# A change to a kernel

A Trainium2 kernel in Tile. Each change is traced through the code before it is run; then its result is given, and at the end why.

## The inputs

From the reference program:

~~~python
kernel_name = 'mk_sandwich_d2_jaxref_r8_7ec8b8'
~~~

The reference program's inputs, by name, type and shape:

~~~text
L0_attn_x: float32 [16, 256, 128]
L0_attn_in_proj_w: float32 [128, 512]
L0_attn_conv_w: float32 [256, 4]
L0_attn_conv_b: float32 [256]
L0_attn_x_proj_w: float32 [256, 40]
L0_attn_dt_proj_w: float32 [8, 256]
L0_attn_dt_proj_b: float32 [256]
L0_attn_A_log: float32 [256, 16]
L0_attn_D_param: float32 [256]
L0_attn_out_proj_w: float32 [256, 128]
L0_ffn_wq: float32 [128, 128]
L0_ffn_bq: float32 [128]
L0_ffn_wk: float32 [128, 128]
L0_ffn_bk: float32 [128]
L0_ffn_wv: float32 [128, 128]
L0_ffn_bv: float32 [128]
L0_ffn_wo: float32 [128, 128]
L0_ffn_bo: float32 [128]
L0_ffn_ln1_g: float32 [128]
L0_ffn_ln1_b: float32 [128]
L0_ffn_ln2_g: float32 [128]
L0_ffn_ln2_b: float32 [128]
L0_ffn_wr: float32 [128, 8]
L0_ffn_w1: float32 [8, 128, 512]
L0_ffn_b1: float32 [8, 512]
L0_ffn_w2: float32 [8, 512, 128]
L0_ffn_b2: float32 [8, 128]
L1_attn_W_qkv: float32 [128, 384]
L1_attn_b_qkv: float32 [384]
L1_attn_W_out: float32 [128, 128]
L1_attn_b_out: float32 [128]
L1_ffn_wqkv: float32 [2, 128, 1536]
L1_ffn_q_scale: float32 [2, 64]
L1_ffn_k_scale: float32 [2, 64]
L1_ffn_wo: float32 [2, 512, 128]
L1_ffn_ln_g: float32 [2, 128]
L1_ffn_ln_b: float32 [2, 128]
L1_ffn_w1: float32 [2, 128, 682]
L1_ffn_b1: float32 [2, 682]
L1_ffn_w2: float32 [2, 341, 128]
L1_ffn_b2: float32 [2, 128]
~~~

## The kernel

This version passes the check below. Parts that the changes do not touch are left out, as marked.

~~~python
from contextlib import ExitStack
import numpy as np
import concourse.bass as bass
import concourse.tile as tile
from concourse import mybir
from concourse._compat import with_exitstack
F32 = mybir.dt.float32
F32R = mybir.dt.float32r
BF16 = mybir.dt.bfloat16
I32 = mybir.dt.int32
AF = mybir.ActivationFunctionType
ALU = mybir.AluOpType
AX = mybir.AxisListType
PSUM = bass.MemoryType.PSUM
EPS = 1e-5
def host_constants():
    c = {}
    p = np.arange(128)
    sel8 = np.zeros((128, 8, 128), np.float32)
    for gi in range(8):
        for col in range(128):
            sel8[:, gi, col] = ((p % 64) // 8 == gi) & ((p % 8) == col // 16)
    c["c_sel8"] = sel8
    selT = np.zeros((128, 4, 32), np.float32)
    for j in range(4):
        selT[p, j, j * 8 + p // 16] = 1.0
    c["c_selT"] = selT
    c["c_ident"] = np.eye(128, dtype=np.float32)
    c["c_iota8"] = np.tile(np.arange(8, dtype=np.float32), (128, 1))
    sc0 = np.ones((128, 16, 5), np.float32)
    sc0[:, :, 0] = 0.0
    c["c_scan0"] = sc0
    c["c_off2"] = np.tile(np.array([[1, -1], [0, 1023]], np.float32), (128, 1, 1))
    sB = np.zeros((128, 2, 128), np.float32)
    for i in range(2):
        for col in range(128):
            sB[8 + 16 * i + col % 16, i, col] = sB[72 + 16 * i + col % 16, i, col] = 1.0
    c["c_selB"] = sB
    c["c_bd4"] = np.where((p[:, None] % 32) // 8 == np.arange(32)[None, :] // 8, 0.0, -1e30).astype(np.float32)
    o2 = np.zeros((128, 32), np.float32)
    o2[0:64, 0] = o2[64:128, 1] = 1.0
    c["c_ones2"] = o2
    c["c_zero"] = np.zeros((128, 256), np.float32)
    c["c_slot"] = (p[:, None] + 128 * np.arange(8)[None, :]).astype(np.float32)
    c["c_tri"] = np.triu(np.ones((128, 128), np.float32), 1)
    c["c_bd"] = (p[:, None] // 8 == np.arange(16)[None, :]).astype(np.float32)
    lm = np.full((128, 384), -1e30, np.float32)
    q, k = np.arange(128)[:, None], np.arange(256)[None, :]
    def ok(qi):
        win = qi // 64
        return (k <= qi) & (qi <= k + 64) & (k // 64 <= win) & (k // 64 >= win - 1)
# ... lines 52 to 54 left out
    c["c_lmask2"] = np.ascontiguousarray(lm2)
    f = np.float32
    half = np.arange(0, 64, 2, dtype=f)
    inv = (f(1.0) / np.power(f(10000.0), half / f(64))).astype(f)
    tt = np.arange(256, dtype=f)
    fr = tt[:, None] * inv[None, :]
    fr = np.concatenate([fr, fr], axis=-1)
    base = (half + f(0.4 * 64)) / f(1.4 * 64)
    sc = np.power(base[None, :], ((tt - f(128)) / f(32))[:, None])
    sc = np.concatenate([sc, sc], axis=-1)
    sg = np.where(np.arange(64) < 32, f(-1), f(1))[None, :]
    cos, sin = np.cos(fr), np.sin(fr) * sg
    rot = np.stack([cos * sc, sin * sc, cos / sc, sin / sc], axis=1).astype(f)
    rt = np.tile(rot.reshape(256, 2, 2, 64).transpose(3, 1, 2, 0), (2, 1, 1, 1))
    c["c_rotT"] = np.ascontiguousarray(rt)
# ... lines 70 to 77 left out
def sandwich_kernel(ctx, tc, t, stages=(1, 2, 3, 4, 5), NU=8):
    nc = tc.nc
    V, A, G, T, S = nc.vector, nc.scalar, nc.gpsimd, nc.tensor, nc.sync
    C = 1024
    per = ctx.enter_context(tc.tile_pool(name="per", bufs=1))
    dram = ctx.enter_context(tc.tile_pool(name="dram", bufs=1, space=bass.MemoryType.DRAM))
    def ldc(pool, name, shape, src, eng=None):
        x = pool.tile(shape, F32, tag=name, name=name)
        (eng or S).dma_start(x, src)
        return x
    def column(pool, name, src):
        return ldc(pool, name, [128, 1], src.rearrange("(p o) -> p o", o=1))
    A.preload_act_table_set("natural_log_exp_and_others")
    X = per.tile([128, 32, 128], F32, tag="X", name="X")
    xin = t["L0_attn_x"].rearrange("b (h p) d -> p (b h) d", p=128)
    for q in range(8):
        S.dma_start(X[:, 4 * q:4 * q + 4, :], xin[:, 4 * q:4 * q + 4, :])
    ident = ldc(per, "ident", [128, 128], t["c_ident"], A)
    LG = per.tile([128, 32, 8], F32, tag="LG", name="LG")
    IX = per.tile([128, 32, 2], F32, tag="IX", name="IX")
    LC = per.tile([128, 32, 2], F32, tag="LC", name="LC")
    MX = per.tile([128, 32, 2], F32, tag="MX", name="MX")
    iot = ldc(per, "iot", [128, 8], t["c_iota8"])
    cnt16 = per.tile([128, 16], F32, tag="cnt16", name="cnt16")
    V.memset(cnt16, 0.0)
    x2d = dram.tile([128, 32, 128], F32, tag="x2d", name="x2d")
    bufs = [dram.tile([8 * C, 128], F32, tag=f"buf{j}", name=f"buf{j}") for j in range(2)]
    ybuf = dram.tile([8 * C, 128], F32, tag="ybuf", name="ybuf")
    scat = []
    def rsqrt_eps(pool, var, n, tag, clip=False, shape=None):
        ve = pool.tile([128, n], F32, tag=tag + "ve", name=tag + "ve")
# ... lines 109 to 113 left out
        y = pool.tile([128, n], F32, tag=tag + "y", name=tag + "y")
        A.activation(y, ve, AF.Ln)
        A.activation(y, y, AF.Exp, scale=-0.5)
        q = pool.tile([128, n], F32, tag=tag + "q", name=tag + "q")
        V.tensor_tensor(q, y, y, ALU.mult)
        V.scalar_tensor_tensor(q, q, -0.5, ve, ALU.mult, ALU.mult)
        r = pool.tile([128, n], F32, tag=tag + "r", name=tag + "r")
        V.scalar_tensor_tensor(r, q, 1.5, y, ALU.add, ALU.mult)
        return r
    def row_stats(pool, srcs, tag):
        n = len(srcs)
        st = pool.tile([128, n, 6], F32, tag=tag + "st", name=tag + "st")
        mv = pool.tile([128, n, 2], F32, tag=tag + "mv", name=tag + "mv")
        for i, s in enumerate(srcs):
            V.bn_stats(st[:, i, :], s)
            V.bn_aggr(mv[:, i, :], st[:, i, :])
        return mv
    def scale_shift(pool, mv, r, n, tag):
        s = pool.tile([128, n], F32, tag=tag + "ss", name=tag + "ss")
        V.scalar_tensor_tensor(s, mv[:, :, 0], -1.0, r, ALU.mult, ALU.mult)
        return s
    def ln_coeffs(pool, srcs, tag):
        mv = row_stats(pool, srcs, tag)
        r = rsqrt_eps(pool, mv[:, :, 1], len(srcs), tag)
        return r, scale_shift(pool, mv, r, len(srcs), tag), mv
    def g_affine(out, in_, scale, shift):
        G.tensor_scalar(out, in_, scale, shift, ALU.mult, ALU.add)
    def transposes(dst, srcs):
        for i, s in enumerate(srcs):
            T.transpose(dst[:, 128 * i:128 * i + 128], s, ident)
    def pipeline(parts):
        steps = sorted(((a + (b - a) * i / n, k) for k, (a, b, n, _) in enumerate(parts) for i in range(n)))
        for _, k in steps:
            next(parts[k][3], None)
        for p in parts:
            assert next(p[3], "end") == "end"
    def phase1():
        with ExitStack() as pc:
            w = pc.enter_context(tc.tile_pool(name="mw", bufs=1))
            psg = pc.enter_context(tc.tile_pool(name="psg", bufs=2, space=PSUM))
            psy = pc.enter_context(tc.tile_pool(name="psy", bufs=1, space=PSUM))
            psm = pc.enter_context(tc.tile_pool(name="psm", bufs=1, space=PSUM))
            pss = pc.enter_context(tc.tile_pool(name="pss", bufs=2, space=PSUM))
            psa = pc.enter_context(tc.tile_pool(name="psa", bufs=2, space=PSUM))
            def ld(name, shape, src, eng=None):
                return ldc(w, name, shape, src, eng)
            def wt(name, shape, dt=F32):
                return w.tile(shape, dt, tag=name, name=name)
            setup = tc.tile_pool(name="mset", bufs=1)
# ... lines 163 to 178 left out
            wc = sp.tile([128, 4, 256], F32, tag="wc", name="wc")
            for k in range(4):
                V.tensor_tensor(wc[:, k, :], inw[:, 0:256], cwb[:, :, k], ALU.mult)
            def split(name, shape, src):
                hi, lo = wt(name + "h", shape, F32R), wt(name + "l", shape, F32R)
                A.copy(hi, src)
                V.tensor_tensor(lo, src, hi, ALU.subtract)
                return hi, lo
            wcs = split("wc", [128, 4, 256], wc)
            wzs = split("wz", [128, 256], inw[:, 256:512])
            dtws = split("dtw", [128, 256], dtw)
            selBf = ldc(sp, "selBf", [128, 2, 128], t["c_selB"])
            selB = wt("selB", [128, 2, 128], F32R)
            V.tensor_copy(selB, selBf)
            zf = ldc(sp, "zf", [128, 256], t["c_zero"])
            pjs = []
            for i in range(2):
                d = wt(f"pj{i}", [128, 512], F32R)
                for q in range(2):
                    V.tensor_copy(d[:, 256 * q:256 * q + 256], zf)
                pjs.append(d)
            pa = psm.tile([128, 512], F32, tag="m", name="pa")
            T.transpose(pa[:, 0:32], alog, ident[0:32, 0:32])
            aneg = wt("aneg", [128, 32])
            A.activation(aneg, pa[:, 0:32], AF.Exp)
            V.tensor_scalar(aneg, aneg, -1.0, None, ALU.mult)
            das = []
            for i in range(3):
                d = wt(f"da{i}", [128, 2, 256])
                G.memset(d, 0.0)
                das.append(d)
            xT, xL = (wt(nm, [128, 2, 259], F32R) for nm in ("xT", "xL"))
            for d in (xT, xL):
                V.tensor_copy(d[:, :, 0:3], zf[:, 0:6].rearrange("p (b t) -> p b t", b=2))
            aw = {nm: ld("aw" + nm, [128, 128], t["L0_ffn_w" + nm], A) for nm in "qkvo"}
            l1g, l1b = column(w, "l1g", t["L0_ffn_ln1_g"]), column(w, "l1b", t["L0_ffn_ln1_b"])
            l2g, l2b = column(w, "l2g", t["L0_ffn_ln2_g"]), column(w, "l2b", t["L0_ffn_ln2_b"])
            bcol = {nm: column(w, "ab" + nm, t["L0_ffn_b" + nm]) for nm in "qkv"}
            bo_bc = ld("bo_bc", [128, 128], t["L0_ffn_bo"].partition_broadcast(128))
            wr = ld("wr", [128, 8], t["L0_ffn_wr"])
            SC = 8 ** -0.5
            pb = psm.tile([128, 512], F32, tag="m", name="pb")
            for i, nm in enumerate("qkv"):
                T.matmul(pb[:, i:i + 1], aw[nm], l1b, start=True, stop=True)
            for i, nm in enumerate("qkv"):
                V.tensor_tensor(bcol[nm], bcol[nm], pb[:, i:i + 1], ALU.add)
            V.tensor_scalar(bcol["q"], bcol["q"], SC, None, ALU.mult)
            V.tensor_scalar(aw["q"], aw["q"], l1g, SC, ALU.mult, ALU.mult)
            V.tensor_scalar(aw["k"], aw["k"], l1g, None, ALU.mult)
            V.tensor_scalar(aw["v"], aw["v"], l1g, None, ALU.mult)
            onesf = wt("onesf", [128, 128])
            V.memset(onesf, 1.0)
            bvx, l2x = sp.tile([128, 128], F32, tag="bvx", name="bvx"), sp.tile([128, 128], F32, tag="l2x", name="l2x")
            V.tensor_scalar(bvx, onesf, bcol["v"], None, ALU.mult)
            V.tensor_scalar(l2x, onesf, l2b, None, ALU.mult)
            pb2 = psa.tile([128, 512], F32, tag="a", name="pb2")
            T.matmul(pb2[:, 0:128], bvx, aw["o"], start=True, stop=True)
            T.matmul(pb2[:, 128:136], l2x, wr, start=True, stop=True)
            V.tensor_tensor(bo_bc, bo_bc, pb2[:, 0:128], ALU.add)
            br_bc = wt("br_bc", [128, 8])
            V.tensor_copy(br_bc, pb2[:, 128:136])
            V.tensor_scalar(wr, wr, l2g, None, ALU.mult)
            Q4fs, K4fs = [], []
            for i in range(2):
                for lst, nm, val in ((Q4fs, "Q4f", 0.0), (K4fs, "K4f", 1.0)):
                    d = wt(f"{nm}{i}", [128, 4, 256])
                    G.memset(d, val)
                    lst.append(d)
            VXs = []
            for i in range(3):
                vx = wt(f"VX{i}", [128, 2, 16, 32])
                G.memset(vx, 0.0)
                G.memset(vx[:, :, :, 8:9], 1.0)
                VXs.append(vx)
            tri = ld("tri", [128, 128], t["c_tri"])
            sc0 = ld("sc0", [128, 16, 5], t["c_scan0"])
            off2 = ld("off2", [128, 2, 2], t["c_off2"])
            zt = wt("zt", [128, 1, 128])
            G.memset(zt, 0.0)
            for b in bufs:
                for q in range(8):
                    S.dma_start(b[C * q:C * q + C, :].rearrange("(p i) d -> p i d", p=128), zt.to_broadcast([128, 8, 128]))
            setup.__exit__(None, None, None)
            fk = pc.enter_context(tc.tile_pool(name="fk", bufs=2))
            ak = pc.enter_context(tc.tile_pool(name="ak", bufs=2))
            sm = pc.enter_context(tc.tile_pool(name="sm", bufs=2))
            nda = [0]
            def ft(name, shape=None, dt=F32, bufs=3):
                return fk.tile(shape or [128, 512], dt, tag="ftmp" if dt == F32 else "ftmpr", bufs=bufs, name=name)
            fronts = {}
            def front(u):
# ... lines 270 to 274 left out
                pT = psm.tile([128, 512], F32, tag="m", name="pT")
                transposes(pT, [xn[:, i, :] for i in range(4)])
                pTb = pT.rearrange("p (b t) -> p b t", b=2)
                A.copy(xT[:, :, 3:259], pTb)
                V.tensor_tensor(xL[:, :, 3:259], pTb, xT[:, :, 3:259], ALU.subtract)
                yield
                xz = fk.tile([128, 4, 512], F32, tag="xz", name="xz")
                for c in range(4):
                    px = psm.tile([128, 2, 256], F32, tag="m", name="px")
                    cs = slice(128 * (c % 2), 128 * (c % 2) + 128)
                    taps = [(wcs, k, slice(k, k + 256)) for k in range(4)] if c < 2 else [(wzs, None, slice(3, 259))]
                    mms = []
                    for (wh, wl), k, ts in taps:
                        wh, wl = (x[:, cs] if k is None else x[:, k, cs] for x in (wh, wl))
                        mms += [(wh, xT[:, :, ts]), (wh, xL[:, :, ts]), (wl, xT[:, :, ts])]
                    for n, (a, b) in enumerate(mms):
                        T.matmul(px, a, b, start=(n == 0), stop=(n == len(mms) - 1))
                    if c < 2:
                        A.activation(xz[:, c, :], px.rearrange("p b t -> p (b t)"), AF.Identity, bias=convb[:, c:c + 1])
                    else:
                        A.copy(xz[:, c, :], px.rearrange("p b t -> p (b t)"))
                    yield
                A.activation(xz, xz, AF.Silu)
                tc.keep_in_program_order(A.preload_act_table_set("natural_log_exp_and_others"))
                pd = psm.tile([128, 512], F32, tag="m", name="pd")
# ... lines 300 to 302 left out
                A.copy(pj[0:40], pd[0:40])
                V.tensor_tensor(pj[64:104], pd[0:40], pj[0:40], ALU.subtract)
                yield
                rep = []
                for i, nm in enumerate("BC"):
                    pb = psm.tile([128, 512], F32, tag="m", name="pb" + nm)
                    T.matmul(pb, selB[:, i, :], pj, start=True, stop=True)
                    rp = fk.tile([128, 512], F32, tag="rep" + nm, name="rep" + nm)
# ... lines 311 to 314 left out
                for dc in range(2):
                    pe = psm.tile([128, 512], F32, tag="m", name="pe")
# ... lines 317 to 323 left out
                    A.activation(e1, e1, AF.Ln, bias=1.0)
                    G.tensor_tensor(dt, dt, e1, ALU.add)
                    du = ft("du")
                    G.tensor_tensor(du, dt, xz[:, dc, :], ALU.mult)
                    for nm, src in (("t", dt), ("u", du)):
                        for h in range(2):
                            k = fk.tile([128, 512], F32R, tag=f"st{nm}{h}", bufs=2, name=f"st{nm}{h}")
                            r0 = slice(64 * h, 64 * h + 64)
                            A.copy(k[64 * h:64 * h + 64], src[r0])
                            if h == 0:
                                V.tensor_tensor(k[64:128], src[r0], k[0:64], ALU.subtract)
                            else:
                                V.tensor_tensor(k[0:64], src[r0], k[64:128], ALU.subtract)
                            stk[nm, dc, h] = k
                        yield
                fronts[u] = xz, rep, stk
            def loop(u):
                xz, rep, stk = fronts.pop(u)
                Xu = X[:, 4 * u:4 * u + 4, :]
                yg = fk.tile([128, 2, 512], F32, tag="yg", bufs=1, name="yg")
                for dc in range(2):
                    py = psy.tile([128, 512], F32, tag="y", name="py")
                    for j in range(4):
                        hcs = []
                        for ct in range(4):
                            gl = ct * 4 + j
                            g, half, gi = dc * 16 + gl, gl // 8, gl % 8
                            p1 = psg.tile([128, 2, 256], F32, tag="g", name="p1")
# ... lines 352 to 355 left out
                            p2 = psg.tile([128, 512], F32, tag="g", name="p2")
                            T.matmul(p2, sel8[:, gi, :], stk["u", dc, half], start=True, stop=True)
                            hh = fk.tile([128, 512], F32, tag="h", bufs=5, name="hh")
                            V.tensor_tensor(hh, p2, rep[0], ALU.mult)
                            V.tensor_tensor_scan(hh, da.rearrange("p b t -> p (b t)"), hh, 0.0, ALU.mult, ALU.add)
                            G.tensor_tensor(hh, hh, rep[1], ALU.mult)
                            hcs.append(hh)
                            yield
                        for ct in range(4):
# ... lines 365 to 367 left out
                po = psy.tile([128, 4, 128], F32, tag="y", name="po")
# ... lines 369 to 372 left out
                lno = fk.tile([128, 4, 128], F32, tag="h", bufs=5, name="lno")
                for i in range(4):
                    V.tensor_scalar(lno[:, i, :], po[:, i, :], mv[:, i, 0:1], r[:, i:i + 1], ALU.subtract, ALU.mult)
                G.tensor_tensor(Xu, Xu, lno, ALU.add)
            def at(name, shape=None, tag=None, dt=F32, bufs=2):
                return ak.tile(shape or [128, 256], dt, tag=tag or name, bufs=bufs, name=name)
            def pa(name, shape):
                return psa.tile(shape, F32, tag="a", name=name)
            heads = {}
            def attn_qkv(b):
                Q4f, K4f = Q4fs[b % 2], K4fs[b % 2]
                Xb = X[:, 2 * b:2 * b + 2, :]
                r, s, mv = ln_coeffs(sm, [Xb[:, i, :] for i in range(2)], "c")
                v2 = sm.tile([128, 2], F32, tag="v2", name="v2")
                V.tensor_tensor(v2, mv[:, :, 1], r, ALU.mult)
                V.tensor_tensor(v2, v2, r, ALU.mult)
                r1 = rsqrt_eps(sm, v2, 2, "d")
                rr = sm.tile([128, 2, 2], F32, tag="rr", name="rr")
                V.tensor_tensor(rr[:, 0, :], r, r1, ALU.mult)
                V.tensor_tensor(rr[:, 1, :], s, r1, ALU.mult)
                rs = sm.tile([128, 2, 2], F32, tag="rs1", bufs=5, name="rs1")
                V.tensor_copy(rs[:, 0, :], r)
                V.tensor_copy(rs[:, 1, :], s)
                hn = at("hn", [128, 2, 128], "atmp")
                for i in range(2):
                    A.activation(hn[:, i, :], Xb[:, i, :], AF.Identity, scale=rr[:, 0, i:i + 1], bias=rr[:, 1, i:i + 1])
                ph = pa("ph", [128, 256])
                transposes(ph, [hn[:, i, :] for i in range(2)])
                hT = at("hT", None, "atmp")
                A.copy(hT, ph)
                yield
                VX = VXs[b % 3]
                pq = pa("pq", [128, 2, 256])
                xq = at("xq", [128, 2, 256], "xq", bufs=1)
                for i, nm in enumerate("qk"):
                    T.matmul(pq[:, i, :], aw[nm], hT, start=True, stop=True)
                for i, nm in enumerate("qk"):
                    A.activation(xq[:, i, :], pq[:, i, :], AF.Identity, bias=bcol[nm])
                yield
                hi = at("hi", [128, 2, 256], "qhi", F32R, 1)
                lo = at("lo", [128, 2, 256], "qlo", F32R, 1)
                V.tensor_copy(hi, xq)
                V.tensor_tensor(lo, xq, hi, ALU.subtract)
                K4 = at("K4", [128, 4, 256], "K4", F32R, 3)
                Q4 = at("Q4", [128, 4, 256], "Q4", F32R)
                for i, (nm, f, d) in enumerate((("q", Q4f, Q4), ("k", K4f, K4))):
                    sd = dram.tile([16, 3, 8, 256], F32, tag="sd" + nm, bufs=2, name="sd" + nm)
                    for j, x in enumerate((hi, lo, hi) if i == 0 else (hi, hi, lo)):
                        S.dma_start(sd[:, j], x[:, i, :].bitcast(F32))
                    for r_ in range(4):
                        S.dma_start(f[32 * r_:32 * r_ + 24], sd.rearrange("(g r) j d t -> r (j d) g t", r=4)[r_])
                    G.tensor_scalar(d, f, 1.0, 0.0, ALU.mult, ALU.add)
                    yield
                pv = pa("pv", [128, 2, 128])
                for i in range(2):
                    T.matmul(pv[:, i, :], hT[:, 128 * i:128 * i + 128], aw["v"], start=True, stop=True)
                A.copy(VX[:, :, :, 0:8], pv.rearrange("p i (h d) -> p i h d", h=16))
                heads[b] = Q4, K4, rs
            def attn_max(b):
                Q4, K4, rs = heads[b]
                Q4f = Q4fs[b % 2]
                nmx = sm.tile([128, 2, 4, 4], F32, tag="nmx", name="nmx")
                for i in range(2):
                    for r_ in range(4):
                        for g in (0, 2):
                            pS = pss.tile([128, 2, 256], F32, tag="s", name="pS")
                            for k in range(2):
                                T.matmul(pS[:, k, :], Q4[32 * r_:32 * r_ + 24, g + k, 128 * i:128 * i + 128], K4[32 * r_:32 * r_ + 24, g + k, :], start=True, stop=True)
                            V.tensor_reduce(nmx[:, i, g:g + 2, r_], pS, AX.X, ALU.max, negate=True)
                            yield
                nm2 = sm.tile([128, 2, 16, 2], F32R, tag="nm2", name="nm2")
                nmf = nmx.rearrange("p i g r -> p i (g r)")
                V.tensor_copy(nm2[:, :, :, 0], nmf)
                V.tensor_tensor(nm2[:, :, :, 1], nmf, nm2[:, :, :, 0], ALU.subtract)
                pm = pa("pm", [32, 256])
                transposes(pm, [nm2[:, i].rearrange("p h j -> p (h j)").bitcast(F32) for i in range(2)])
                mT = at("mT", [32, 256], "atmp")
                A.copy(mT, pm)
                md = dram.tile([16, 2, 256], F32, tag="md", bufs=2, name="md")
                S.dma_start(md.rearrange("h j t -> (h j) t"), mT)
                for r_ in range(4):
                    S.dma_start(Q4f[32 * r_ + 24:32 * r_ + 26], md.rearrange("(g r) j t -> r j g t", r=4)[r_])
                Q4b = at("Q4b", [128, 4, 256], dt=F32R)
                G.tensor_scalar(Q4b, Q4f, 1.0, 0.0, ALU.mult, ALU.add)
                heads[b] = Q4b, K4, rs
            def attn_out(b, H2s):
                ho = 2 * (b % 2)
                if ho == 0:
                    H2s[b // 2] = ak.tile([128, 4, 128], F32, tag="H2", name="H2")
                H2 = H2s[b // 2]
                Q4b, K4, rs = heads.pop(b)
                VX = VXs[b % 3]
                ogs = [at("og", [128, 2, 256]) for _ in range(2)]
                for g in range(4):
                    po = pa("po", [128, 256])
                    es = []
                    for r_ in range(4):
                        pS = pss.tile([128, 2, 256], F32, tag="s", name="pST")
                        for kt in range(2):
                            T.matmul(pS[:, kt, :], K4[32 * r_:32 * r_ + 26, g, 128 * kt:128 * kt + 128], Q4b[32 * r_:32 * r_ + 26, g, :], start=True, stop=True)
                        e = ak.tile([128, 2, 256], F32, tag="E", bufs=5, name="E")
                        A.activation(e, pS, AF.Exp)
                        es.append(e)
                        yield
                    for kt in range(2):
                        for r_ in range(4):
                            T.matmul(po[32 * r_:32 * r_ + 32, :], VX[:, kt, 4 * g + r_, :], es[r_][:, kt, :], start=(kt == 0), stop=(kt == 1))
                    A.copy(ogs[g // 2][:, g % 2, :], po)
                    yield
                o = at("o", [128, 2, 16, 8], "otmp")
                for i in range(2):
                    pt = pa("pt", [128, 16, 32])
                    for g in range(4):
                        T.transpose(pt[:, 4 * g:4 * g + 4, :].rearrange("p r k -> p (r k)"), ogs[g // 2][:, g % 2, 128 * i:128 * i + 128], ident)
                    rc = sm.tile([128, 16], F32, tag="rc", name="rc")
                    V.reciprocal(rc, pt[:, :, 8])
                    V.tensor_tensor(o[:, i], pt[:, :, 0:8], rc[:, :, None].to_broadcast([128, 16, 8]), ALU.mult)
                pt2 = pa("pt2", [128, 256])
                transposes(pt2, [o[:, i].rearrange("p h d -> p (h d)") for i in range(2)])
                oT = at("oT", None, "otmp")
                A.copy(oT, pt2)
                yield
                xnb = at("xnb", [128, 2, 128], bufs=1)
                for i in range(2):
                    g_affine(xnb[:, i, :], X[:, 2 * b + i, :], rs[:, 0, i:i + 1], rs[:, 1, i:i + 1])
                G.tensor_tensor(xnb, xnb, bo_bc[:, None, :].to_broadcast([128, 2, 128]), ALU.add)
                pw = pa("pw", [128, 2, 128])
                for i in range(2):
                    T.matmul(pw[:, i, :], oT[:, 128 * i:128 * i + 128], aw["o"], start=True, stop=True)
                X2 = at("X2", [128, 2, 128], "otmp")
                V.tensor_tensor(X2, pw, xnb, ALU.add)
                S.dma_start(x2d[:, 2 * b:2 * b + 2, :], X2)
                yield
                r, s, _ = ln_coeffs(sm, [X2[:, i, :] for i in range(2)], "e")
                for i in range(2):
                    g_affine(H2[:, ho + i, :], X2[:, i, :], r[:, i:i + 1], s[:, i:i + 1])
                p3 = pa("p3", [128, 256])
                transposes(p3, [H2[:, ho + i, :] for i in range(2)])
                h2T = at("h2T", None, "otmp")
                A.copy(h2T, p3)
                pl = pa("pl", [128, 2, 8])
                for i in range(2):
                    T.matmul(pl[:, i, :], h2T[:, 128 * i:128 * i + 128], wr, start=True, stop=True)
                V.tensor_tensor(LG[:, 2 * b:2 * b + 2, :], pl, br_bc[:, None, :].to_broadcast([128, 2, 8]), ALU.add)
            def route(u, H2s):
                H2 = H2s.pop(u)
                us = slice(4 * u, 4 * u + 4)
                io = iot[:, None, :].to_broadcast([128, 4, 8])
                oh = sm.tile([128, 4, 2, 8], F32, tag="oh", name="oh")
                lg = LG[:, us, :]
                for j in range(2):
                    mx, ix = MX[:, us, j], IX[:, us, j]
                    V.tensor_reduce(mx, lg, AX.X, ALU.max)
                    q = sm.tile([128, 4, 8], F32, tag="rq", name="rq")
                    V.tensor_tensor(q, lg, mx[:, :, None].to_broadcast([128, 4, 8]), ALU.is_equal)
                    V.scalar_tensor_tensor(q, q, -8.0, io, ALU.mult, ALU.add)
                    V.tensor_reduce(ix, q, AX.X, ALU.min)
                    V.tensor_tensor(oh[:, :, j, :], q, ix[:, :, None].to_broadcast([128, 4, 8]), ALU.is_equal)
                    if j == 0:
                        lg = sm.tile([128, 4, 8], F32, tag="lg2", name="lg2")
                        V.scalar_tensor_tensor(lg, oh[:, :, 0, :], -3e38, LG[:, us, :], ALU.mult, ALU.add)
                ixs, lcs = IX[:, us, :], LC[:, us, :]
                V.tensor_scalar(ixs, ixs, 8.0, None, ALU.add)
                ohf = oh.rearrange("p i j e -> p (i j e)")
                pp = psa.tile([128, 2, 4, 16], F32, tag="a", name="pp")
                T.matmul(pp[:, 0].rearrange("p i e -> p (i e)"), tri, ohf, start=True, stop=True)
                T.matmul(pp[:, 1].rearrange("p i e -> p (i e)"), onesf, ohf, start=True, stop=True)
                arr = sm.tile([128, 16, 5], F32, tag="arr", name="arr")
                V.tensor_copy(arr[:, :, 0], cnt16)
                V.tensor_copy(arr[:, :, 1:5], pp[:, 1].rearrange("p i e -> p e i"))
                inc = sm.tile([128, 16, 5], F32, tag="inc", name="inc")
                V.tensor_tensor_scan(inc.rearrange("p e i -> p (e i)"), sc0.rearrange("p e i -> p (e i)"), arr.rearrange("p e i -> p (e i)"), 0.0, ALU.mult, ALU.add)
                V.tensor_copy(cnt16, inc[:, :, 4])
                loc = sm.tile([128, 4, 16], F32, tag="loc", name="loc")
                V.tensor_tensor(loc, pp[:, 0], inc[:, :, 0:4].rearrange("p e i -> p i e"), ALU.add)
                V.tensor_tensor(loc, loc, oh.rearrange("p i j e -> p i (j e)"), ALU.mult)
                V.tensor_reduce(lcs, loc.rearrange("p i (j e) -> p i j e", j=2), AX.X, ALU.add)
                v = sm.tile([128, 4, 2], F32, tag="rv", name="rv")
                V.tensor_scalar(v, lcs, float(C), -65536.0, ALU.is_lt, ALU.mult)
                sl = sm.tile([128, 4, 2], F32, tag="rs", name="rs")
                V.tensor_tensor(sl, lcs, off2[:, 0:1, :].to_broadcast([128, 4, 2]), ALU.mult)
                V.tensor_tensor(sl, sl, off2[:, 1:2, :].to_broadcast([128, 4, 2]), ALU.add)
                V.scalar_tensor_tensor(sl, ixs, float(C), sl, ALU.mult, ALU.add)
                si = sm.tile([128, 4, 2], I32, tag="si", bufs=3, name="si")
                V.scalar_tensor_tensor(si, v, 65536.0, sl, ALU.add, ALU.add)
                for i in range(4):
                    for j in range(2):
                        ins = G.indirect_dma_start(bufs[j][:], bass.IndirectOffsetOnAxis(ap=si[:, i, j:j + 1], axis=0), H2[:, i, :], None, bounds_check=8 * C - 1, oob_is_err=False)
                        for k in scat:
                            tc.declare_no_dep(ins.ins, k.ins, reason="distinct rows")
                        scat.append(ins)
                yield
            parts, H2 = [], {}
            AT = 3.01
            for u in range(NU):
                if 1 in stages:
                    parts.append((2 * u + -2, 2 * u + 0, 14, front(u)))
                    parts.append((2 * u, 2 * u + 2, 34, loop(u)))
                if 2 in stages:
                    for b in (2 * u, 2 * u + 1):
                        at_ = b + AT
                        parts.append((at_ + -1, at_ + -1 + 1, 5, attn_qkv(b)))
                        parts.append((at_ + 0, at_ + 0 + 1, 18, attn_max(b)))
                        parts.append((at_ + 1.5, at_ + 1.5 + 1.1, 25, attn_out(b, H2)))
                    parts.append((at_ + 1.5 + 1.2, at_ + 1.5 + 1.3, 2, route(u, H2)))
            pipeline(parts)
    def phase2():
        with ExitStack() as pc:
            w = pc.enter_context(tc.tile_pool(name="ew", bufs=1))
            wk = pc.enter_context(tc.tile_pool(name="ek", bufs=2))
            sm = pc.enter_context(tc.tile_pool(name="es", bufs=1))
            psm = pc.enter_context(tc.tile_pool(name="epsm", bufs=4, space=PSUM))
            psh = pc.enter_context(tc.tile_pool(name="epsh", bufs=4, space=PSUM))
            def s3(name, shape=None, dt=F32):
                return sm.tile(shape or [128, 32, 8], dt, tag=name, name=name)
            w1f = ldc(w, "w1f", [128, 8, 512], t["L0_ffn_w1"].rearrange("e c f -> c e f"), A)
            w2f = ldc(w, "w2f", [128, 8, 4, 128], t["L0_ffn_w2"].rearrange("e (k p) d -> p e k d", p=128), A)
            b1r = ldc(w, "b1r", [32, 128], t["L0_ffn_b1"].rearrange("e (k p) -> (e k) p", p=128))
            b2b = ldc(w, "b2b", [128, 8, 128], t["L0_ffn_b2"].rearrange("e d -> (e d)").partition_broadcast(128))
            g2c, b2c = column(w, "g2c", t["L0_ffn_ln2_g"]), column(w, "b2c", t["L0_ffn_ln2_b"])
            b1c = w.tile([128, 8, 4], F32, tag="b1c", name="b1c")
            sid = ldc(w, "sid", [128, 8], t["c_slot"])
            pb = psm.tile([128, 512], F32, tag="m", name="pb1")
            T.transpose(pb[:, 0:32], b1r, ident[0:32, 0:32])
            V.tensor_copy(b1c, pb[:, 0:32].rearrange("p (e k) -> p e k", e=8))
            pb2 = psm.tile([128, 512], F32, tag="m", name="pb2")
# ... lines 599 to 602 left out
            w1h = w.tile([128, 8, 512], F32R, tag="w1h", name="w1h")
            w1l = w.tile([128, 8, 512], F32R, tag="w1l", name="w1l")
            for e in range(8):
                V.tensor_scalar(w1h[:, e], w1f[:, e], g2c, None, ALU.mult)
                V.scalar_tensor_tensor(w1l[:, e], w1f[:, e], g2c, w1h[:, e], ALU.mult, ALU.subtract)
            n1 = cnt16[:, 0:8]
            m2 = s3("m2", [128, 8, 8])
            V.tensor_tensor(m2, sid[:, None, :].to_broadcast([128, 8, 8]), n1[:, :, None].to_broadcast([128, 8, 8]), ALU.is_ge)
            ybs = []
            for e in range(8):
                be = []
                for j in range(2):
                    b = wk.tile([128, 8, 128], F32, tag=f"be{j}", name=f"be{j}")
                    d = S.dma_start(b, bufs[j][C * e:C * e + C, :].rearrange("(i p) d -> p i d", p=128))
                    for k in scat:
                        tc.add_manual_dep(d.ins, k.ins.name, mybir.DependencyInfo(mybir.DependencyClass.Sync, mybir.DependencyReason.DATA), reason="rows are in place")
                    be.append(b)
                for i in range(8):
                    V.scalar_tensor_tensor(be[0][:, i, :], be[1][:, i, :], m2[:, e, i:i + 1], be[0][:, i, :], ALU.mult, ALU.add)
                ye = wk.tile([128, 8, 128], F32, tag="ye", name="ye")
                for hf in range(2):
                    pt = psm.tile([128, 512], F32, tag="m", name="pt")
                    transposes(pt, [be[0][:, 4 * hf + i, :] for i in range(4)])
                    xh = wk.tile([128, 512], F32R, tag="xh", name="xh")
                    xl = wk.tile([128, 512], F32R, tag="xl", name="xl")
                    A.copy(xh, pt)
                    V.tensor_tensor(xl, pt, xh, ALU.subtract)
                    hs = []
                    for k in range(4):
                        ph = psh.tile([128, 512], F32, tag="h", name="ph")
                        sl = slice(128 * k, 128 * k + 128)
                        T.matmul(ph, w1h[:, e, sl], xh, start=True, stop=False)
                        T.matmul(ph, w1h[:, e, sl], xl, start=False, stop=False)
                        T.matmul(ph, w1l[:, e, sl], xh, start=False, stop=True)
                        h = wk.tile([128, 512], F32, tag=f"hh{k}", name=f"hh{k}")
# ... lines 638 to 642 left out
                    py = psm.tile([128, 4, 128], F32, tag="m", name="py")
# ... lines 644 to 648 left out
            def bc8(x):
                return x[:, :, None].to_broadcast([128, 32, 8])
# ... lines 651 to 682 left out
            for u in range(NU):
                x2 = wk.tile([128, 4, 128], F32, tag="x2", name="x2")
                S.dma_start(x2, x2d[:, 4 * u:4 * u + 4, :])
                for i in range(4):
                    ti = 4 * u + i
                    for j, p in enumerate((p1, p2)):
                        y = wk.tile([128, 128], F32, tag="yy", bufs=8, name="yy")
# ... lines 690 to 696 left out
    def phase3():
        with ExitStack() as pc:
            w = pc.enter_context(tc.tile_pool(name="lw", bufs=1))
            psq = pc.enter_context(tc.tile_pool(name="lpq", bufs=2, space=PSUM))
            pss = pc.enter_context(tc.tile_pool(name="lps", bufs=3, space=PSUM))
            pso = pc.enter_context(tc.tile_pool(name="lpo", bufs=1, space=PSUM))
            psf = pc.enter_context(tc.tile_pool(name="lpf", bufs=2, space=PSUM))
            SC = 8 ** -0.5
            setup = tc.tile_pool(name="lset", bufs=1)
# ... lines 706 to 709 left out
            cwo = w.tile([128, 4, 4, 128], F32, tag="cwo", name="cwo")
# ... lines 711 to 721 left out
            selR = w.tile([16, 4, 128], F32R, tag="selR", name="selR")
            V.tensor_copy(selR, selRf)
            Ysh = []
            for i in range(2):
                d = w.tile([128, 4, 128], F32, tag=f"Ysh{i}", name=f"Ysh{i}")
                V.memset(d, 0.0)
                Ysh.append(d)
            ge = w.tile([128, 3, 512], F32, tag="ge", name="ge")
            V.memset(ge[:, 2, :], 0.0)
            def split(name, shape, src):
                hi = w.tile(shape, F32R, tag=name + "h", name=name + "h")
                lo = w.tile(shape, F32R, tag=name + "l", name=name + "l")
                A.copy(hi, src)
                V.tensor_tensor(lo, src, hi, ALU.subtract)
                return hi, lo
            L = []
            for l in range(2):
# ... lines 739 to 743 left out
                b1 = w.tile([128, 6], F32, tag=f"b1{l}", name=f"b1{l}")
                pb = psf.tile([128, 512], F32, tag="f", name="pb")
# ... lines 746 to 758 left out
                w2 = w.tile([128, 3, 128], F32, tag=f"w2{l}", name=f"w2{l}")
# ... lines 760 to 763 left out
                tabs = w.tile([128, 2, 2, 256], F32, tag=f"tab{l}", name=f"tab{l}")
                qs = sp.tile([128, 2, 2], F32, tag="qs", name="qs")
# ... lines 766 to 776 left out
            wk = pc.enter_context(tc.tile_pool(name="lk", bufs=1))
            sm = pc.enter_context(tc.tile_pool(name="ls", bufs=2))
            def sb(name, shape=None, tag=None, dt=F32, bufs=1):
                return wk.tile(shape or [128, 4, 128], dt, tag=tag or name, bufs=bufs, name=name)
            def st(name, shape, dt=F32):
                return sm.tile(shape, dt, tag=name, name=name)
            def pf(name, shape):
                return psf.tile(shape, F32, tag="f", name=name)
            def pq(name, shape):
                return psq.tile(shape, F32, tag="q", name=name)
            def norm4(dst, src, tag):
                r, s, _ = ln_coeffs(sm, [src[:, i, :] for i in range(4)], tag)
                for i in range(4):
                    g_affine(dst[:, i, :], src[:, i, :], r[:, i:i + 1], s[:, i:i + 1])
            Ys, QK, OT = {}, {}, {}
            def attn1(u):
# ... lines 793 to 857 left out
                yd = dram.tile([512, 128], F32, tag="yd", bufs=2, name="yd")
# ... lines 859 to 864 left out
            def begin(u):
                Y = Ys[u] = sb("Y", bufs=4)
                norm4(Y, X[:, 4 * u:4 * u + 4, :], "i")
                yield
            def finish(u):
                Y, Xu = Ys.pop(u), X[:, 4 * u:4 * u + 4, :]
                norm4(Y, Y, "j")
                G.tensor_tensor(Xu, Xu, Y, ALU.add)
                yield
            def shifted(ysh, Y):
                S.dma_start(ysh[:, :, 0:64], Y[:, :, 0:64])
                S.dma_start(ysh[1:128, :, 64:128], Y[0:127, :, 64:128])
                S.dma_start(ysh[0:1, 1::2, 64:128], Y[127:128, 0::2, 64:128])
            def hilo(src, n, pool, tag):
                pt = pool("pth", [128, 128 * n])
                transposes(pt, [src[:, i, :] for i in range(n)])
                hi, lo = (sb(x, [128, 128 * n], x + tag, F32R) for x in ("hi", "lo"))
                A.copy(hi, pt)
                V.tensor_tensor(lo, pt, hi, ALU.subtract)
                return hi, lo
            def mm3(out, lh, rh):
                T.matmul(out, lh[0], rh[0], start=True, stop=False)
                T.matmul(out, lh[0], rh[1], start=False, stop=False)
                T.matmul(out, lh[1], rh[0], start=False, stop=True)
# ... lines 889 to 896 left out
                def get(c):
                    pR = pf("pR", [128, 2, 256])
                    for k in range(2):
                        T.matmul(pR[:, k, :], selR[:, 2 * c + k, :], rT, start=True, stop=True)
                    return pR
                return get
            def qkv(b, l):
# ... lines 904 to 907 left out
                rq = sm.tile([128, 2, 8], F32, tag="rq", bufs=3, name="rq")
# ... lines 909 to 957 left out
            def inner(b, l):
# ... lines 959 to 963 left out
                for n in range(5):
                    if n < 4:
                        pp = [pss.tile([128, 2, 128], F32, tag="s", name="ps") for _ in range(2)]
# ... lines 967 to 973 left out
                        E = got[n] = sb("E", [128, 2, 2, 128], bufs=3)
# ... lines 975 to 978 left out
                    if n > 0:
                        c = n - 1
                        E = got.pop(c)
                        pt = pss.tile([128, 2, 2, 128], F32, tag="s", name="pte")
# ... lines 983 to 985 left out
                        if c % 2 == 0:
                            po = pso.tile([128, 2, 256], F32, tag="o", name="po")
# ... lines 988 to 1065 left out
_INS = [
# ... lines 1067 to 1074 left out
def kernel(**inputs):
    import concourse.bacc as bacc
    from concourse.bass_utils import run_bass_kernel_spmd
    nc = bacc.Bacc("TRN2", target_bir_lowering=False, num_devices=1)
    arrays = {n: np.ascontiguousarray(inputs[n]) for n in _INS}
    arrays.update(host_constants())
    aps = {n: nc.dram_tensor(n, a.shape, mybir.dt.from_np(a.dtype), kind="ExternalInput").ap() for n, a in arrays.items()}
    aps["out"] = nc.dram_tensor("out", (16, 256, 128), F32, kind="ExternalOutput").ap()
    with tile.TileContext(nc, schedule_with_timeline_sim=True) as tc:
        sandwich_kernel(tc, aps)
    r = run_bass_kernel_spmd(nc, [arrays], core_ids=[0])
    return r.results[0]["out"]
~~~

## The check

Each version is built for the chip and then run in the instruction-level simulator with its race detector on. The run must end, and the outputs must be finite and agree with the reference within bounds. A version can fail by a data race, a semaphore race, a deadlock, NaN or inf, wrong values, a read of memory that it has not written, or a refusal by the build. The simulator fills memory that was never written with NaN and refuses most reads of bytes that still belong to an earlier tile. Tile gives a tile its slot at its first write; tiles of one tag take their slots in the order in which the code first writes them, while other ready work may be reordered; a deadlock over slots is found when the kernel is built. The race detector takes semaphore waits and drains, with what follows from them, as order. Queue order serves between TensorE's matmuls and transposes, except in the row-tile case below; on another engine it does not order a compute instruction's write after an earlier compute instruction's read, whatever the distance. It also counts as data races, when nothing orders them, two engines on one PSUM bank and 32-partition quadrant, reads included; two matmuls from different row tiles of one tiling mode into one bank and quadrant; and two Pool instructions in which different Q7 cores both read or both write the same 16 partitions, the cores being counted from each operand's start partition. A wait on an engine's compute instruction covers its earlier compute instructions. Most reads of SBUF or PSUM bytes last written under another tensor's name are refused, padding included.

## Change 1, to the kernel above

~~~diff
--- before.py
+++ after.py
@@ -421,7 +421,10 @@
                         S.dma_start(sd[:, j], x[:, i, :].bitcast(F32))
                     for r_ in range(4):
                         S.dma_start(f[32 * r_:32 * r_ + 24], sd.rearrange("(g r) j d t -> r (j d) g t", r=4)[r_])
-                    G.tensor_scalar(d, f, 1.0, 0.0, ALU.mult, ALU.add)
+                    if i == 0:
+                        G.tensor_scalar(d, f, 1.0, 0.0, ALU.mult, ALU.add)
+                    else:
+                        K4 = f.bitcast(F32R)
                     yield
                 pv = pa("pv", [128, 2, 128])
                 for i in range(2):
~~~

### Trace

1. One hunk, in `attn_qkv`.
   - For `i == 0`, the Pool copy from `f` (`Q4f`) into `d` (`Q4`, float32r) stays.
   - For `i == 1`, the copy from `K4f` into the `K4` tile goes, and `K4 = f.bitcast(F32R)` binds a view of `K4fs[b % 2]`.
   - The pool tag `K4` (3 bufs, [128, 4, 256], 4 KiB per partition each) is then named but never written. No PSUM bank or hand-written semaphore is touched.

2. Which bytes does the view name, and were they written? `K4fs` holds two persistent tiles from `wt(f"{nm}{i}", [128, 4, 256])`, filled by `G.memset(d, val)` with 1.0. Each batch then overwrites partitions 32r to 32r+23 by `S.dma_start(f[32 * r_:32 * r_ + 24], ...)`. `attn_max` reads 24 rows and `attn_out` 26, so rows 24 and 25 supply the ones. Every byte read has been written, and the view belongs to the same tile, so this closes.

3. Are the bits usable as float32r? `hi` and `lo` are written as F32R by `V.tensor_copy(hi, xq)` and `V.tensor_tensor(lo, xq, hi, ALU.subtract)`. They pass unchanged through `sd` by `bitcast(F32)`. The value 1.0 is exact. The values therefore equal those of the removed copy. Whether the builder insists that a float32r matmul operand be written by an instruction with a float32r output is something the Trainium skill does not say. It stays an open build risk, and the verdict cannot rest on it.

4. Does the removed copy carry an order that the matmuls need? The matmuls read the tile that the four DMAs fill, so Tile's access history makes the first K reads wait for those DMAs directly. `attn_max(b)` starts at `b + AT`, after the last `attn_qkv(b)` step. Within that batch the order is sound.

5. How long must `K4` live? `heads[b] = Q4, K4, rs` hands it to `attn_max`, which puts it back as `heads[b] = Q4b, K4, rs`. `attn_out(b)` pops it and reads it in every `pST` matmul. Before the change, three slots of the `K4` tag covered batches b, b+1 and b+2. Now there are two storages, so batch b and batch b+2 share one. The question is whether `attn_qkv(b+2)` writes before `attn_out(b)` ends.

6. The clock of `pipeline`, relative to `b + AT`:
   - `attn_qkv(b+2)` runs from 1 to 2 in 5 steps, at 1.0, 1.2, 1.4, 1.6 and 1.8. Its first yield follows `hT` and the second follows `xq`. The third closes the q trip, and the step at 1.6 runs the k trip with its DMAs into `K4fs[b % 2]`.
   - `attn_out(b)` begins at 1.5 in 25 steps of 0.044: 1.500, 1.544, 1.588, 1.632 and so on.

7. First trips with b = 0: steps 1.500, 1.544 and 1.588 issue the score matmuls for g = 0, r_ = 0, 1, 2 from batch 0's keys. Step 1.6 of `attn_qkv(2)` then writes batch 2's keys into `K4fs[0]`. Step 1.632 issues g = 0, r_ = 3 through the view of `K4fs[0]`. That read follows the write in program order. Thirteen of the sixteen heads therefore use batch 2's keys with batch 0's `Q4b` and `VX`.

8. Is it a race or a deadlock instead? Tile records the write after the first three heads' reads, then the later reads after the write, and waits on both. The DMAs wait for batch 0's early matmuls, which do not depend on batch 2. Everything is ordered and nothing circles. The ordering itself delivers the wrong keys.

9. A middle trip, b = 7: `attn_qkv(9)` rewrites `K4fs[1]` at the same relative 1.6, with the same loss. Last trips: NU = 8 gives b = 0 to 15. Batches 14 and 15 have no b+2 and come out right. Batches 0 to 13 are wrong.

10. `Q4fs` also has two buffers. Its consumers read `Q4` or `Q4b`, both separate copies, and `attn_max(b)` ends its use of `Q4f` by relative 1.0, before step 1.4 rewrites it. `VXs` has three buffers, so values are not overtaken. Only the keys lose their copy.

11. Can it be hidden or turn non-finite? The softmax numerator and its ones-column denominator use the same `E`, so results are ordinarily finite, but the weights belong to another sequence. They change `X2`, the logits `LG` and the routing. A build refusal over the unrounded operand is possible. The ordered overwrite of keys is certain from the printed lines, so the forecast is finite, wrong values.

Verdict before the run: it gives wrong values (chance of passing: 3 in 100).

### Result

The version produced NaN or inf.

~~~text
NonfiniteError: dt.float32@pST_1973_set:[[512, 128], [1, 512]]_acted has 77 nonfinite elements, 0.11749267578125%
~~~

## Trying a fix

Step 7's overwritten keys: `pST` scores them against the old maximum in `Q4b`, so `A.activation(e, pS, AF.Exp)` likely overflows; 77 of 65,536 is the printed 0.1175%. Step 11's finite forecast missed this. A third `K4fs` tile restores the lifetime that `K4`'s three slots gave.

~~~diff
--- before.py
+++ after.py
@@ -240,6 +240,6 @@
             V.tensor_scalar(wr, wr, l2g, None, ALU.mult)
             Q4fs, K4fs = [], []
-            for i in range(2):
-                for lst, nm, val in ((Q4fs, "Q4f", 0.0), (K4fs, "K4f", 1.0)):
+            for i in range(3):
+                for lst, nm, val in ((Q4fs, "Q4f", 0.0), (K4fs, "K4f", 1.0))[i // 2:]:
                     d = wt(f"{nm}{i}", [128, 4, 256])
                     G.memset(d, val)
@@ -381,5 +381,5 @@
             heads = {}
             def attn_qkv(b):
-                Q4f, K4f = Q4fs[b % 2], K4fs[b % 2]
+                Q4f, K4f = Q4fs[b % 2], K4fs[b % 3]
                 Xb = X[:, 2 * b:2 * b + 2, :]
                 r, s, mv = ln_coeffs(sm, [Xb[:, i, :] for i in range(2)], "c")
@@ -414,7 +414,6 @@
                 V.tensor_copy(hi, xq)
                 V.tensor_tensor(lo, xq, hi, ALU.subtract)
-                K4 = at("K4", [128, 4, 256], "K4", F32R, 3)
                 Q4 = at("Q4", [128, 4, 256], "Q4", F32R)
-                for i, (nm, f, d) in enumerate((("q", Q4f, Q4), ("k", K4f, K4))):
+                for i, (nm, f, d) in enumerate((("q", Q4f, Q4), ("k", K4f, None))):
                     sd = dram.tile([16, 3, 8, 256], F32, tag="sd" + nm, bufs=2, name="sd" + nm)
                     for j, x in enumerate((hi, lo, hi) if i == 0 else (hi, hi, lo)):
~~~

Batch b+3 rewrites the shared tile at relative 2.6, after `attn_out(b)` issues its last `pST` at 2.292, so the keys survive. The third tile adds 4 KiB per partition to `mw`, while the dropped `K4` tag gives back 12 KiB from `ak`. The setup peak, with `mset` open, grows by 4 KiB and rests partly on left-out lines. The float32r view already reached the simulator, so a pass is likely. Chance of passing: 88 in 100.

The patched version passed the check.

The run confirms that three `K4fs` tiles, used modulo 3, cure the fault; the patched version was not run on a chip. It confirms that the tiles fit, but no space figure, and it tests no hunk alone. The Pool copy of the keys stays dropped; the price is one persistent tile in `mw`. Another place to mend is the clock: with the refill left at relative 1.6, `attn_out(b)` would have to issue its last `pST` before it. An earlier start of `attn_out(b)` alone would not do, because `heads[b]` gets `Q4b` at about 0.889 and the last `pST` comes 0.792 after the start.

## Why change 1 failed

The deciding rule comes from the code: a buffer that several batches share must not be refilled before its last reader in program order. In the original kernel, the Pool copy into three rotating `K4` slots protected batch b's keys while `K4fs` was refilled. A chip is harmed: the program order itself delivers the wrong keys (chip not run).

The trace in hindsight. The cause was reached in steps 6 to 9; the symptom was lost in step 11. It said "the softmax numerator and its ones-column denominator use the same `E`, so results are ordinarily finite". That shows only that a common factor cancels once `E` is finite; it was never asked whether `E` is.

The printed code answers it: `V.tensor_reduce(nmx[:, i, g:g + 2, r_], pS, AX.X, ALU.max, negate=True)` reads scores made with the keys of batch b in `attn_max`, and rows 24 and 25 of `Q4b`, against the ones in the same rows of the keys, add those negated maxima. The subtracted maximum does not bound scores made with keys of b+2. Nothing clamps the input of `AF.Exp`, so an excess of more than about 88.7 gives inf at `E`. How large the excess gets depends on the data, but the risk was visible and was not weighed.

Step 3's open build risk did not materialise: the failing run reached the activation, and the patched version passed with the same float32r view. The counts in steps 6, 7 and 9 hold. Step 9's "come out right" is shown only for the attention of batches 14 and 15: `V.tensor_copy(arr[:, :, 0], cnt16)` carries the routing counts of earlier batches into theirs, so their outputs are not shown to be right.

To carry over. When a change drops a copy that gave an operand its own rotating slots, compare the refill's place in program order with that of the last reader. In a softmax, if the maximum was taken before the refill and the scores after it, check the exponential for overflow before forecasting finite wrong values.
